# A change to a kernel

A Trainium2 kernel in raw Bass. Each change is traced through the code before it is run; then its result is given, and at the end why.

## The inputs

From the reference program:

~~~python
kernel_name = 'mk_conv_preact_d2_conv_nhwc128_r4_1607e8'
~~~

The reference program's inputs, by name, type and shape:

~~~text
x: float32 [1, 96, 96, 32]
L0_conv_mask: float32 [1, 96, 96]
L0_conv_ln_gamma: float32 [32]
L0_conv_ln_beta: float32 [32]
L0_conv_w_bias: float32 [4, 32]
L0_conv_wq: float32 [4, 32, 32]
L0_conv_wk: float32 [4, 32, 32]
L0_conv_wv: float32 [4, 32, 32]
L0_conv_wg: float32 [4, 32, 32]
L0_conv_bg: float32 [4, 32]
L0_conv_wo: float32 [32, 128]
L0_conv_bo: float32 [32]
L1_conv_mask: float32 [1, 96, 96]
L1_conv_ln_in_w: float32 [32]
L1_conv_ln_in_b: float32 [32]
L1_conv_a_g_w: float32 [32, 32]
L1_conv_a_g_b: float32 [32]
L1_conv_a_p_w: float32 [32, 32]
L1_conv_a_p_b: float32 [32]
L1_conv_b_g_w: float32 [32, 32]
L1_conv_b_g_b: float32 [32]
L1_conv_b_p_w: float32 [32, 32]
L1_conv_b_p_b: float32 [32]
L1_conv_g_w: float32 [32, 32]
L1_conv_g_b: float32 [32]
L1_conv_ln_out_w: float32 [32]
L1_conv_ln_out_b: float32 [32]
L1_conv_z_w: float32 [32, 32]
L1_conv_z_b: float32 [32]
~~~

## The kernel

This version passes the check below. Parts that the changes do not touch are left out, as marked.

~~~python
from contextlib import ExitStack
import concourse.bass as bass
from concourse import mybir
N = 96
C = 32
H = 4
HD = H * C
COPIES = 4
P = 128
TOKENS = N * N
GROUP = 4
BLOCKS = N // GROUP
GN = GROUP * N
CHUNKS = 4
CB = BLOCKS // CHUNKS
BODY = 8
SLOTS = 4
GATES = 3
VALUES = 2
PW = (GATES + VALUES) * C
BANK = 512
QUADS = BLOCKS // 4
FIRST_STACK = 4
STORES = 3
EPS = 1e-5
INF = 1e9
def triangle_kernel(nc, x, mask0, gamma0, beta0, w_bias, wq, wk, wv, wg, bg, wo, bo,
                    mask1, ln_in_w, ln_in_b, a_g_w, a_g_b, a_p_w, a_p_b, b_g_w, b_g_b, b_p_w, b_p_b,
                    g_w, g_b, ln_out_w, ln_out_b, z_w, z_b, out):
    f32 = mybir.dt.float32
    f32r = mybir.dt.float32r
    ALU = mybir.AluOpType
    ACT = mybir.ActivationFunctionType
    AX = mybir.AxisListType
    ctx = ExitStack()
    with ctx:
        def sb(name, shape, dt=f32):
            return ctx.enter_context(nc.sbuf_tensor(name, shape, dt))
        def sem(name):
            return ctx.enter_context(nc.semaphore(name))
        maps = sb("maps", [N, 3, BLOCKS, GROUP, C])
        xt = maps[:, 0]
        res = sb("res", [N, BLOCKS, GROUP, C])
        work = maps[:, 1]
        square = maps[:, 2]
        gate_sb = sb("gate_sb", [N, BLOCKS, GROUP, C])
        x_stack = sb("x_stack", [P, GROUP, BLOCKS, N], f32r)
        ident = sb("ident", [P, P])
# ... lines 49 to 69 left out
        gb = sb("gb", [P, 6])
# ... lines 71 to 82 left out
        members = sb("members", [P, GROUP])
# ... lines 84 to 88 left out
        tri_z = sb("tri_z", [P, GROUP, C])
        tri_b = sb("tri_b", [P, PW + C], f32r)
        rows_hi = sb("rows_hi", [2, PW + C], f32r)
        lo_row = sb("lo_row", [2, 1])
        ones_r = sb("ones_r", [P, N], f32r)
        stat = sb("stat", [P, QUADS + 6])
        tok = sb("tok", [N, 4, BLOCKS, GROUP])
# ... lines 96 to 106 left out
        v_sb = sb("v_sb", [P, 2, GROUP, HD])
        g_sb = sb("g_sb", [HD, 2, GROUP, N])
        o_sb = sb("o_sb", [HD, 2, GROUP, N])
        w_wide2 = g_sb.rearrange("p s f n -> p (s f n)")[:, 0:3 * C * GROUP].rearrange(
            "p (n c f) -> p n c f", n=3, f=GROUP)
        SHARED = max(3 * BLOCKS * N, 2 * C * N + BLOCKS * N)
# ... lines 113 to 117 left out
        x_parts = shared[:, BLOCKS * N:3 * BLOCKS * N].rearrange("p (t b j) -> p t b j", t=2, j=N)
        ab = shared[0:N, 0:2 * C * N].rearrange("k (t h i) -> k t h i", t=2, h=C)
        zn_t = shared[:, 2 * C * N:2 * C * N + BLOCKS * N].rearrange("p (b j) -> p b j", j=N)
        tn_t = zn_t
        blocks_t = square.rearrange("j b f c -> j (b f c)").rearrange("j (b c f) -> j b c f", c=C, f=GROUP)
        squared_d = work.rearrange("j b f c -> j (b f c)").rearrange("j (b c f) -> j b c f", c=C, f=GROUP)
        tri_t = xt
        mask_flat = maps[0:2 * GROUP].rearrange("p t b f c -> p (t b f c)").rearrange(
            "p (b n) -> p b n", b=BLOCKS)
        gates_ab, masked = (probs[:, 2 * t:2 * t + 2].rearrange("j s h k -> j s (h k)")[:, :, 0:GROUP * VALUES * C]
                            .rearrange("j s (f c) -> j s f c", f=GROUP) for t in range(2))
        bias_t = gate_sb[0:GROUP * H].rearrange("p b f c -> p (b f c)")[:, 0:BLOCKS * N].rearrange(
            "p (b j) -> p b j", j=N)
        banks = [ctx.enter_context(nc.psum_tensor(f"bank{n}", [P, BANK], f32)) for n in range(8)]
        bank_ug = banks[0]
        bank_v = banks[1]
        bank_w = banks[7]
# ... lines 135 to 145 left out
        dve_chain = sem("dve_chain")
# ... lines 147 to 165 left out
        var_ready = sem("var_ready")
        root_ready = sem("root_ready")
        centering_ready = sem("centering_ready")
        d_done = sem("d_done")
        d_squared = sem("d_squared")
        normed = sem("normed")
        centered = sem("centered")
        squared = sem("squared")
        tri_normed = sem("tri_normed")
        transposed = sem("transposed")
        x_t_ready = sem("x_t_ready")
        parts_ready = sem("parts_ready")
        stacked = sem("stacked")
        stacked_more = sem("stacked_more")
        bias_mm = sem("bias_mm")
# ... lines 181 to 203 left out
        block_t = sem("block_t")
        zn_ready = sem("zn_ready")
        proj_done = sem("proj_done")
        gates_ready = sem("gates_ready")
        ab_ready = sem("ab_ready")
        tri_done = sem("tri_done")
        tri_copied = sem("tri_copied")
        tn_ready = sem("tn_ready")
        z_done = sem("z_done")
        out_ready = sem("out_ready")
        stored = sem("stored")
        def row(v):
            return v.rearrange("(o c) -> o c", o=1)
        def need(eng, s, value):
            if not isinstance(value, int) or value > 0:
                eng.wait_ge(s, value)
# ... lines 220 to 222 left out
        S_AHEAD, T_BEHIND, PV_BEHIND = 2, 3, 4
        U_AHEAD = 3
        Y_AFTER = 2 * GROUP + 1
        STEPS = N - GROUP + Y_AFTER + 2
        def live(r, m):
            return 0 <= BODY * r + m < N if isinstance(r, int) else True
        def group(r, m):
            return r * (BODY // GROUP) + m // GROUP
        def par(m):
            return (m // GROUP) % 2
        def uses(r, m):
            return r + m // BODY + 1
        def run_steps(eng, step):
            for m in range(BODY):
                step(0, m)
            with eng.Fori(1, N // BODY - 2) as r:
                for m in range(BODY):
                    step(r, m)
            for s in range(N - 2 * BODY, STEPS):
                step(s // BODY, s % BODY)
        BIAS_AFTER = 3
        RAW_EARLY = 4
        def raw_bank(q, layer):
            return (q + 4 * layer) % 8
        PROJECT_AFTER = 3
        W_ALL = 3 * HD + H + 6 + C
        CONSTS = 4
        STAGED = 6
        ZEROED = 4
        WEIGHT_DMAS = 16 * (9 + len(norm_rows))
        WEIGHT2_DMAS = 16 * (3 + len(tri_weights) + len(tri_biases))
        block = ctx.enter_context(nc.Block())
        @block.sync
        def _(sp):
            for f in range(GROUP):
                sp.dma_start(xt[:, :, f, :],
                             x[0, f * BLOCKS:(f + 1) * BLOCKS].rearrange("b j c -> j b c")).then_inc(x_loaded[f], 16)
            for n, v in enumerate(norm_rows):
# ... lines 261 to 266 left out
            for n, v in enumerate(tri_biases):
                sp.dma_start(rows_in[:, n * C:(n + 1) * C], row(v).to_broadcast([2, C])).then_inc(weights2_loaded, 16)
            def stack(at, blocks, done):
                for k in range(COPIES):
                    sp.dma_start(x_stack[k * C:(k + 1) * C, :, bass.ds(at, blocks), :].bitcast(f32).rearrange("c f b j -> c f (b j)"),
                                 x_parts[:, k % 2, bass.ds(at, blocks), :].rearrange("p b j -> p (b j)")).then_inc(done, 16)
# ... lines 273 to 284 left out
            def stage(g, p):
                sp.dma_start(xs[:, p].bitcast(f32),
                             x_stack[:, :, bass.ds(g, 1), :].rearrange("p f b j -> p f (b j)").bitcast(f32)
                             ).then_inc(staged[p], 16)
                sp.dma_start(bias_lo[N:N + 2, p].bitcast(f32).rearrange("t f h k -> t f (h k)"),
                             mask_flat[:, bass.ds(g, 1), :]).then_inc(staged[p], 16)
                for t, split_done in enumerate((u_hi, u_lo)):
                    sp.wait_ge(split_done, g + 1)
                    for k in (2 * t, 2 * t + 1):
                        sp.dma_start(
                            u_st[k * C:(k + 1) * C, p].bitcast(f32).rearrange("c h f k -> c h (f k)"),
                            u_split[:, p, t].bitcast(f32)).then_inc(staged[p], 16)
            def step_sp(r, m):
                if m % GROUP or not live(r, m + GROUP):
                    return
                g = group(r, m) + 1
                need(sp, scores_done, GROUP * (g - 1))
                stage(g, par(m + GROUP))
                if m == 0 and live(r, BODY + GROUP * (FIRST_STACK - 2)):
                    need(sp, stacked_more, 16 * COPIES * r)
                    stack(2 * r + FIRST_STACK, 2, stacked_more)
# ... lines 306 to 318 left out
        def _(pool):
            pool.memset(ident[:, :], 0.0).then_inc(ident_zeroed, 1)
            pool.wait_ge(ident_zeroed, 1)
            pool.affine_select(out=ident[:, :], in_=ident[:, :], compare_op=ALU.not_equal, fill=1.0,
                               base=0, pattern=[[-1, P]], channel_multiplier=1).then_inc(ident_made, 1)
            pool.wait_ge(ident_made, 1)
            zeros = (probs_t[N:P, :, :, :], v_sb[N:P, :, :, :], bias_hi[N:P, :, :].bitcast(f32),
                     bias_lo[N:P, :, :, :, :].bitcast(f32))
            for n, at in enumerate(zeros):
                pool.memset(at, 0.0).then_inc(zeroed, 1)
                pool.wait_ge(zeroed, n + 1)
            pool.wait_ge(weights_loaded, WEIGHT_DMAS)
            over_heads = mask_v[:, None, :].to_broadcast([N, H, N])
            pool.tensor_scalar(mask_v[:, :], mask_in[:, :], -1.0, INF, ALU.add, ALU.mult).then_inc(mask_split, 1)
            pool.wait_ge(mask_split, 1)
            pool.tensor_copy(mask_parts[:, 0].bitcast(f32r), over_heads).then_inc(mask_split, 1)
            pool.wait_ge(mask_split, 2)
            pool.tensor_tensor(mask_parts[:, 1].bitcast(f32r), over_heads, mask_parts[:, 0],
                               ALU.subtract).then_inc(mask_split, 1)
            for f in range(GROUP):
                pool.wait_ge(x_loaded[f], 16)
            for n in range(CHUNKS):
                rows = slice(n * CB, (n + 1) * CB)
                pool.tensor_tensor(res[:, rows], xt[:, rows], bo_row[:, None, None, :].to_broadcast([N, CB, GROUP, C]),
                                   ALU.add).then_inc(biased, 1)
            def normalise(r, m):
                if not live(r, m):
                    return
                pool.wait_ge(rden_ready, BODY * r + m + 1)
                pool.tensor_tensor(probs[:, m % SLOTS], probs[:, m % SLOTS],
                                   rden[:, m, :].unsqueeze(2).to_broadcast([N, H, N]),
                                   ALU.mult).then_inc(probs_ready, 1)
            run_steps(pool, normalise)
        @block.scalar
        def _(act):
            act.dma_start(mask_in[:, :], mask0[0]).then_inc(weights_loaded, 16)
            act.dma_start(wq_in[:, :, :], wq.rearrange("h d c -> d h c")).then_inc(weights_loaded, 16)
            act.dma_start(wk_in[:, :, :], wk.rearrange("h d c -> d h c")).then_inc(weights_loaded, 16)
            act.dma_start(wv_in[:, :], wv.rearrange("h d c -> (h d) c")).then_inc(weights_loaded, 16)
            act.dma_start(wg_in[:, :], wg.rearrange("h d c -> (h d) c")).then_inc(weights_loaded, 16)
            act.dma_start(wb_in[:, :], w_bias).then_inc(weights_loaded, 16)
            act.dma_start(wo_in[:, :], wo).then_inc(weights_loaded, 16)
            act.dma_start(bg_col[:, :], bg.rearrange("h (d o) -> (h d) o", o=1)).then_inc(weights_loaded, 16)
            act.dma_start(bo_row[:, :], row(bo).to_broadcast([N, C])).then_inc(weights_loaded, 16)
            def raw_copy(q, layer):
                act.wait_ge(raw_transposed, QUADS * layer + q + 1)
                act.activation(raw_t[:, 4 * q:4 * q + 4].rearrange("p b j -> p (b j)"),
                               banks[raw_bank(q, layer)][:, 0:GN], ACT.Copy,
                               accum_out=stat[:, q:q + 1]).then_inc(raw_copied, 1)
            def load_table(n, function):
                act.activation(table[:, n:n + 1], ident[0:1, 0:1], function)
            def norm_front(layer):
                for q in range(layer and RAW_EARLY, QUADS):
                    raw_copy(q, layer)
                if not layer:
                    first_weights()
                act.wait_ge(mean_ready, layer + 1)
                act.activation(squares_t, raw_t, ACT.Square, bias=stat[:, QUADS + 1:QUADS + 2],
                               accum_out=stat[:, QUADS + 2:QUADS + 3]).then_inc(chan_squared, 1)
                if not layer:
                    first_copies()
                act.wait_ge(var_ready, 2 * layer + 1)
                act.activation(stat[:, QUADS + 4:QUADS + 5], stat[:, QUADS + 3:QUADS + 4],
                               ACT.Sqrt).then_inc(root_ready, 1)
                for q in range(QUADS):
                    act.wait_ge(d_done, QUADS * layer + q + 1)
                    act.activation(squared_d[:, 4 * q:4 * q + 4].rearrange("j b c f -> j (b c f)"),
                                   banks[q][0:N, :], ACT.Square).then_inc(d_squared, 1)
                    if not layer and q < GROUP:
                        second_diagonals(q)
                act.wait_ge(var_ready, 2 * layer + 2)
                act.activation(tok[:, 2], tok[:, 1], ACT.Sqrt).then_inc(root_ready, 1)
            def first_weights():
                act.wait_ge(weights_loaded, WEIGHT_DMAS)
                act.activation(wq_in[:, :, :], wq_in[:, :, :], ACT.Copy, scale=float(C) ** -0.5).then_inc(wq_scaled, 1)
                act.activation(w_wide[0:H], wb_in[:, :].unsqueeze(2).to_broadcast([H, C, GROUP]), ACT.Copy)
                act.activation(norm_wide[:, :, :], norm_in[:, :].unsqueeze(2).to_broadcast([6, C, GROUP]),
                               ACT.Copy).then_inc(widened, 1)
            def first_copies():
                act.wait_ge(prep_mm, 1)
                act.activation(w_all[:, :], bank_w[:, 0:W_ALL], ACT.Copy).then_inc(prep_copied, 1)
                act.wait_ge(weights2_loaded, WEIGHT2_DMAS)
                for n, w in enumerate((tri_in[:, :], tri_in2[:, :], wz_in[:, :])):
                    rows = w.shape[0]
                    act.activation(w_wide2[0:rows, n], w.unsqueeze(2).to_broadcast([rows, C, GROUP]),
                                   ACT.Copy).then_inc(widened, 1)
            def second_diagonals(f):
                of = members[:, f:f + 1]
                act.wait_ge(prep2_mm, 1)
                act.activation(tri_g[:, f, :], bank_w[:, 0:GATES * C], ACT.Copy, scale=of)
                act.activation(tri_v[:, f, :], bank_w[:, GATES * C:PW], ACT.Copy, scale=of)
                act.activation(tri_z[:, f, :], bank_w[:, PW:PW + C], ACT.Copy, scale=of)
                if f == GROUP - 1:
                    act.activation(mask1_t[:, :], bank_w[0:N, PW + C:PW + C + N], ACT.Copy).then_inc(prep2_copied, 1)
# ... lines 413 to 432 left out
            def high_part(g, p):
                act.wait_ge(u_done, g + 1)
                act.activation(u_split[:, p, 0], bank_ug[:, 0:GN], ACT.Copy).then_inc(u_hi, 1)
# ... lines 436 to 452 left out
            def gate_of(g, p):
                act.wait_ge(g_done, g + 1)
                act.activation(g_sb[:, p].rearrange("p i q -> p (i q)"), bank_ug[:, 0:GN], ACT.Tanh,
                               scale=0.5, bias=bg_half[:, 0:1]).then_inc(g_ready, 1)
# ... lines 457 to 469 left out
            def zn_copy(q):
                act.wait_ge(transposed, QUADS + q + 1)
                act.activation(zn_t[:, 4 * q:4 * q + 4, :].rearrange("p b j -> p (b j)"), banks[6 + q % 2][:, 0:GN],
                               ACT.Identity, scale=gb[:, 2:3], bias=gb[:, 3:4]).then_inc(zn_ready, 1)
            for q in range(PROJECT_AFTER + 1):
                zn_copy(q)
            for b in range(BLOCKS):
                if b and b % 4 == 0 and b // 4 + PROJECT_AFTER < QUADS:
                    zn_copy(b // 4 + PROJECT_AFTER)
                act.wait_ge(proj_done, 2 * b + 1)
                need(act, ab_ready, b - 1)
                gates = banks[b % 2][0:N, 0:GATES * HD].rearrange("p (f c) -> p f c", f=GROUP)
                act.activation(gates_ab[:, b % 2], gates[:, :, 0:2 * C], ACT.Sigmoid).then_inc(gates_ready, 1)
                act.activation(gate_sb[:, b], gates[:, :, 2 * C:3 * C], ACT.Sigmoid).then_inc(gates_ready, 1)
            for b in range(C // GROUP):
                act.wait_ge(tri_done, b + 1)
                act.activation(tri_t[:, :, :, b * GROUP:(b + 1) * GROUP].rearrange("p b f h -> p h f b"),
                               banks[4 + b % 4][0:N, 0:GN].rearrange("p (h f b) -> p h f b", h=GROUP, f=GROUP),
                               ACT.Copy).then_inc(tri_copied, 1)
            for n in range(CHUNKS):
                act.wait_ge(centered, n + 1)
                act.activation(square[:, n * CB:(n + 1) * CB], work[:, n * CB:(n + 1) * CB],
                               ACT.Square).then_inc(squared, 1)
            act.wait_ge(var_ready, 5)
            act.activation(tok[:, 2], tok[:, 1], ACT.Sqrt).then_inc(root_ready, 1)
        @block.vector
        def _(dve):
            chain = [0]
            def link(ins):
                chain[0] += 1
                ins.then_inc(dve_chain, 1)
                dve.wait_ge(dve_chain, chain[0])
            def split(dst, hi, src, lows):
                return dve.scalar_tensor_tensor(dst, hi.bitcast(f32), lows, src, ALU.mult, ALU.add)
            for k in range(COPIES):
# ... lines 505 to 522 left out
            def norm_front(src, layer):
                def by_channel(n):
                    return stat[:, QUADS + n:QUADS + n + 1]
                dve.wait_ge(raw_copied, QUADS * (layer + 1))
                dve.tensor_reduce(by_channel(0), stat[:, 0:QUADS], AX.X, ALU.add).then_inc(chan_total, 1)
                dve.wait_ge(chan_mm, 2 * layer + 1)
                dve.tensor_scalar(by_channel(1), bank_stat[:, 0:1], -1.0, None, ALU.mult).then_inc(mean_ready, 1)
                dve.wait_ge(mean_ready, layer + 1)
                dve.tensor_scalar(centered_t, raw_t, by_channel(1), None, ALU.add).then_inc(chan_centered, 1)
                dve.wait_ge(chan_mm, 2 * layer + 2)
                dve.tensor_scalar(by_channel(3), bank_stat[:, 1:2], EPS, None, ALU.add).then_inc(var_ready, 1)
                dve.wait_ge(root_ready, 2 * layer + 1)
                link(dve.reciprocal(by_channel(5), by_channel(4)))
                dve.tensor_scalar(centering_r[:, :, :], centering[:, :, :], by_channel(5), None,
                                  ALU.mult).then_inc(centering_ready, 1)
                if not layer:
                    weight_stacks()
                for q in range(QUADS):
                    at = slice(4 * q, 4 * q + 4)
                    dve.wait_ge(d_squared, QUADS * layer + q + 1)
                    ins = dve.tensor_reduce(tok[:, 0, at], squared_d[:, at].rearrange("j b c f -> j b f c"),
                                            AX.X, ALU.add)
                link(ins)
                inverse_root(2 * layer + 1)
                for q in range(QUADS):
                    at = slice(4 * q, 4 * q + 4)
                    dve.tensor_tensor(blocks_t[:, at], banks[q][0:N, :].rearrange("j (b c f) -> j b c f", c=C, f=GROUP),
                                      tok[:, 3, at].unsqueeze(2).to_broadcast([N, 4, C, GROUP]),
                                      ALU.mult).then_inc(normed, 1)
            def inverse_root(before):
                dve.tensor_scalar(tok[:, 1], tok[:, 0], 1.0 / C, EPS, ALU.mult, ALU.add).then_inc(var_ready, 1)
                dve.wait_ge(root_ready, before + 1)
                link(dve.reciprocal(tok[:, 3], tok[:, 2]))
            def weight_stacks():
                dve.wait_ge(prep_copied, 1)
                link(dve.tensor_copy(w_hi[:, :], w_all[:, 0:3 * HD]))
                for n, dst in enumerate((wa_st, wv_st, wg_st)):
                    to = dst[:, :] if n else dst[:, :].rearrange("p (c h) -> p h c", h=H)
                    hi, w = (t[:, n * HD:(n + 1) * HD] for t in (w_hi, w_all))
                    if not n:
                        hi, w = (v.rearrange("p (h c) -> p h c", h=H) for v in (hi, w))
                    split(to, hi, w, lo_w[:, 0:1]).then_inc(stacks_made, 1)
            def chunk(n):
                return slice(n * CB, (n + 1) * CB)
            def over_channels(v):
                return v.unsqueeze(3).to_broadcast([N, CB, GROUP, C])
            def layer_norm(src):
                for n in range(CHUNKS):
                    link(dve.tensor_reduce(tok[:, 3, chunk(n)], src[:, chunk(n)], AX.X, ALU.add))
                    link(dve.tensor_scalar(tok[:, 1, chunk(n)], tok[:, 3, chunk(n)], 1.0 / C, None, ALU.mult))
                    dve.tensor_tensor(work[:, chunk(n)], src[:, chunk(n)], over_channels(tok[:, 1, chunk(n)]),
                                      ALU.subtract).then_inc(centered, 1)
                for n in range(CHUNKS):
                    dve.wait_ge(squared, n + 1)
                    ins = dve.tensor_reduce(tok[:, 0, chunk(n)], square[:, chunk(n)], AX.X, ALU.add)
                link(ins)
                inverse_root(4)
                for n in range(CHUNKS):
                    dve.tensor_tensor(blocks_t[:, chunk(n)].rearrange("j b c f -> j b f c"), work[:, chunk(n)],
                                      over_channels(tok[:, 3, chunk(n)]), ALU.mult).then_inc(tri_normed, 1)
            norm_front(xt, 0)
            for b in range(QUADS):
                at = slice(4 * b, 4 * b + 4)
                dve.wait_ge(x_t_ready, b + 1)
                link(dve.tensor_copy(x_parts[:, 0, at, :].bitcast(f32r), x_t[:, at, :]))
                dve.tensor_tensor(x_parts[:, 1, at, :].bitcast(f32r), x_t[:, at, :], x_parts[:, 0, at, :],
                                  ALU.subtract).then_inc(parts_ready, 1)
            dve.wait_ge(weights2_loaded, WEIGHT2_DMAS)
            link(dve.tensor_copy(rows_hi[:, :], rows_in[:, :]))
            split(tri_b[0:2, :], rows_hi[:, :], rows_in[:, :], lo_row[:, 0:1]).then_inc(rows_split, 1)
            def low_part(g, p):
                dve.wait_ge(u_hi, g + 1)
                dve.tensor_tensor(u_split[:, p, 1], bank_ug[:, 0:GN], u_split[:, p, 0].bitcast(f32),
                                  ALU.subtract).then_inc(u_lo, 1)
# ... lines 597 to 606 left out
            def minus_max(r, m):
                dve.wait_ge(scores_done, BODY * r + m + 1)
                dve.tensor_reduce(neg_max[:, m % BODY, :],
                                  bank_s[m % 4][0:N, 0:H * N].rearrange("p (h k) -> p h k", h=H),
                                  AX.X, ALU.max, negate=True).then_inc(max_ready, 1)
# ... lines 612 to 652 left out
            for b in range(BLOCKS):
                dve.wait_ge(gates_ready, 2 * b + 1)
                link(dve.tensor_tensor(
                    masked[:, b % 2], gates_ab[:, b % 2],
                    mask1_t[:, :].rearrange("k (f b) -> k f b", f=GROUP)[:, :, b:b + 1]
                    .to_broadcast([N, GROUP, VALUES * C]), ALU.mult))
                dve.wait_ge(proj_done, 2 * b + 2)
                dve.tensor_tensor(
                    ab.rearrange("k t h (f b) -> k f (t h) b", f=GROUP)[:, :, :, b],
                    banks[2 + b % 2][0:N, 0:VALUES * HD].rearrange("p (f c) -> p f c", f=GROUP),
                    masked[:, b % 2], ALU.mult).then_inc(ab_ready, 1)
            dve.wait_ge(tri_copied, C // GROUP)
            layer_norm(tri_t)
            for b in range(QUADS):
                dve.wait_ge(block_t, b + 1)
                dve.tensor_scalar(tn_t[:, 4 * b:4 * b + 4, :].rearrange("p b j -> p (b j)"), banks[b % 4][:, 0:GN],
                                  gb[:, 4:5], gb[:, 5:6], ALU.mult, ALU.add).then_inc(tn_ready, 1)
            for b in range(QUADS):
                at = slice(4 * b, 4 * b + 4)
                dve.wait_ge(z_done, b + 1)
                link(dve.tensor_tensor(square[:, at], banks[4 + b % 4][0:N, :].rearrange("p (b f c) -> p b f c", f=GROUP, c=C),
                                       gate_sb[:, at], ALU.mult))
                dve.tensor_tensor(square[:, at], square[:, at], res[:, at], ALU.add).then_inc(out_ready, 1)
        @block.tensor
        def _(pe):
            pe.wait_ge(ident_made, 1)
            def fourfold(bank, at, w, moving):
                for k in range(COPIES):
                    mm = pe.matmul(bank[k * C:(k + 1) * C, at], w, moving, start=True, stop=True)
                return mm
            def wide(w):
                return w.rearrange("p c f -> p (c f)")
            def raw_transposes(src, q, layer):
                for n in range(4):
                    mm = pe.transpose(banks[raw_bank(q, layer)][:, n * N:(n + 1) * N],
                                      src[:, 4 * q + n].rearrange("j f c -> j (f c)"), ident[0:N, 0:N])
                mm.then_inc(raw_transposed, 1)
            def norm_front(src, layer):
                for q in range(layer and RAW_EARLY, QUADS):
                    raw_transposes(src, q, layer)
                mean = averaging[:, :, :].rearrange("p f c -> p (f c)")
                pe.wait_ge(chan_total, layer + 1)
                pe.matmul(bank_stat[:, 0:1], mean, stat[:, QUADS:QUADS + 1], start=True, stop=True).then_inc(chan_mm, 1)
                if not layer:
                    first_weights()
                pe.wait_ge(chan_squared, layer + 1)
                pe.matmul(bank_stat[:, 1:2], mean, stat[:, QUADS + 2:QUADS + 3],
                          start=True, stop=True).then_inc(chan_mm, 1)
                if not layer:
                    second_weights()
                pe.wait_ge(centering_ready, layer + 1)
                for q in range(QUADS):
                    for n in range(4):
                        mm = pe.matmul(banks[q][0:N, n * HD:(n + 1) * HD], centered_t[:, 4 * q + n, :],
                                       centering_r[:, :, :].rearrange("p c f -> p (c f)"), start=True, stop=True)
                    mm.then_inc(d_done, 1)
            def block_transposes(q, layer, read):
                pe.wait_ge(normed, QUADS * layer + q + 1)
                need(pe, read, q - 1)
                for n in range(4):
                    mm = pe.transpose(banks[6 + q % 2][:, n * N:(n + 1) * N],
                                      blocks_t[:, 4 * q + n].rearrange("p c f -> p (c f)"), ident[0:N, 0:N])
                mm.then_inc(transposed, 1)
            def first_weights():
                pe.wait_ge(weights_loaded, WEIGHT_DMAS)
                pe.wait_ge(wq_scaled, 1)
                for h in range(H):
                    fourfold(bank_w, slice(h * C, (h + 1) * C), wk_in[:, h, :], wq_in[:, h, :])
                fourfold(bank_w, slice(HD, 2 * HD), wv_in[:, :], ident[:, :])
                fourfold(bank_w, slice(2 * HD, 3 * HD), wg_in[:, :], ident[:, :])
                pe.wait_ge(widened, 1)
                pe.transpose(bank_w[:, 3 * HD:3 * HD + H], wide(w_wide[0:H]), ident[0:H, 0:H])
                pe.transpose(bank_w[:, 3 * HD + H:3 * HD + H + 6], wide(norm_wide[:, :, :]), ident[0:6, 0:6])
                pe.transpose(bank_w[:, 3 * HD + H + 6:W_ALL], wo_in[:, :], ident[0:C, 0:C]).then_inc(prep_mm, 1)
            def second_weights():
                pe.wait_ge(prep_copied, 1)
                for n, (at, rows) in enumerate(((0, HD), (HD, C), (HD + C, C))):
                    pe.wait_ge(widened, n + 2)
                    pe.transpose(bank_w[:, at:at + rows], wide(w_wide2[0:rows, n]), ident[0:rows, 0:rows])
                pe.transpose(bank_w[0:N, PW + C:PW + C + N], mask1_in[:, :], ident[0:N, 0:N]).then_inc(prep2_mm, 1)
# ... lines 733 to 748 left out
            def x_block(g):
                return x_stack[:, :, bass.ds(g, 1), :].rearrange("p f b j -> p f (b j)")
            def u_projection(g):
                need(pe, u_lo, g)
                need(pe, g_ready, g - 2)
                pe.matmul(bank_ug[:, 0:GN], wa_st[:, :], x_block(g), start=True, stop=True).then_inc(u_done, 1)
            def scores_of(r, m):
                g, p, i = group(r, m), par(m), m % GROUP
                if i == 0:
                    pe.wait_ge(staged[p], 16 * STAGED * uses(r, m))
                need(pe, exp_done, BODY * r + m - 3)
                scores = bank_s[m % 4][0:N, 0:H * N]
                pe.matmul(scores, xs[:, p, i, :], u_st[:, p, :, i, :], start=True, stop=False)
                pe.matmul(scores, ident_r[:, :], bias_hi[:, :, :].rearrange("p h k -> p (h k)"),
                          start=False, stop=False)
                pe.matmul(scores, ident_r[:, :], bias_lo[:, p, i].rearrange("p h k -> p (h k)"),
                          start=False, stop=True).then_inc(scores_done, 1)
# ... lines 766 to 835 left out
            def project(b):
                need(pe, gates_ready, 2 * b - 2)
                need(pe, ab_ready, b - 1)
                for bank, w, at, width in ((banks[b % 2], tri_g, 0, GATES * C),
                                           (banks[2 + b % 2], tri_v, GATES * C, VALUES * C)):
                    to = bank[0:N, 0:GROUP * width]
                    pe.matmul(to, ones_r[:, :], tri_b[:, None, at:at + width].to_broadcast([P, GROUP, width]),
                              start=True, stop=False)
                    pe.matmul(to, zn_t[:, b, :], w[:, :, :].rearrange("p f c -> p (f c)"),
                              start=False, stop=True).then_inc(proj_done, 1)
            pe.wait_ge(rows_split, 1)
            for q in range(QUADS + PROJECT_AFTER):
                if q < QUADS:
                    block_transposes(q, 1, zn_ready)
                if q >= PROJECT_AFTER:
                    pe.wait_ge(zn_ready, q - PROJECT_AFTER + 1)
                    for b in range(4 * (q - PROJECT_AFTER), 4 * (q - PROJECT_AFTER) + 4):
                        project(b)
            pe.wait_ge(ab_ready, BLOCKS)
            for b in range(C // GROUP):
                need(pe, tri_copied, b - 3)
                for n in range(GROUP):
                    h = b * GROUP + n
                    mm = pe.matmul(banks[4 + b % 4][0:N, n * N:(n + 1) * N], ab[:, 1, h, :], ab[:, 0, h, :],
                                   start=True, stop=True)
                mm.then_inc(tri_done, 1)
            for b in range(QUADS):
                pe.wait_ge(tri_normed, (4 * b + 3) // CB + 1)
                need(pe, tn_ready, b - 3)
                for n in range(4):
                    mm = pe.transpose(banks[b % 4][:, n * N:(n + 1) * N],
                                      blocks_t[:, 4 * b + n].rearrange("p c f -> p (c f)"), ident[0:N, 0:N])
                mm.then_inc(block_t, 1)
            for b in range(QUADS):
                pe.wait_ge(tn_ready, b + 1)
                need(pe, out_ready, b - 3)
                for n in range(4):
                    at = banks[4 + b % 4][0:N, n * HD:(n + 1) * HD]
                    pe.matmul(at, ones_r[:, :], tri_b[:, None, PW:PW + C].to_broadcast([P, GROUP, C]),
                              start=True, stop=False)
                    mm = pe.matmul(at, tn_t[:, 4 * b + n, :], tri_z[:, :, :].rearrange("p f c -> p (f c)"),
                                   start=False, stop=True)
                mm.then_inc(z_done, 1)
_INS = ["x", "L0_conv_mask", "L0_conv_ln_gamma", "L0_conv_ln_beta", "L0_conv_w_bias", "L0_conv_wq",
        "L0_conv_wk", "L0_conv_wv", "L0_conv_wg", "L0_conv_bg", "L0_conv_wo", "L0_conv_bo", "L1_conv_mask",
        "L1_conv_ln_in_w", "L1_conv_ln_in_b", "L1_conv_a_g_w", "L1_conv_a_g_b", "L1_conv_a_p_w",
        "L1_conv_a_p_b", "L1_conv_b_g_w", "L1_conv_b_g_b", "L1_conv_b_p_w", "L1_conv_b_p_b", "L1_conv_g_w",
        "L1_conv_g_b", "L1_conv_ln_out_w", "L1_conv_ln_out_b", "L1_conv_z_w", "L1_conv_z_b"]
def kernel(**inputs):
# ... lines 885 to 890 left out
    for name in _INS:
        a = _np.ascontiguousarray(inputs[name])
        arrays[f"in_{name}"] = a
        args.append(nc.dram_tensor(f"in_{name}", a.shape, _mybir.dt.from_np(a.dtype), kind="ExternalInput").ap())
    args.append(nc.dram_tensor("out_y", inputs["x"].shape, _mybir.dt.float32, kind="ExternalOutput").ap())
# ... lines 896 to 899 left out
~~~

## The check

Each version is built for the chip and then run in the instruction-level simulator with its race detector on. The run must end, and the outputs must be finite and agree with the reference within bounds. A version can fail by a data race, a semaphore race, a deadlock, NaN or inf, wrong values, a read of memory that it has not written, or a refusal by the build. The simulator fills memory that was never written with NaN and refuses most reads of bytes that still belong to an earlier tile.

## Change 1, to the kernel above

~~~diff
--- before.py
+++ after.py
@@ -20,6 +20,7 @@
 PW = (GATES + VALUES) * C
 BANK = 512
 QUADS = BLOCKS // 4
+TRI_BANKS = C // GROUP
 FIRST_STACK = 4
 STORES = 3
 EPS = 1e-5
@@ -121,7 +122,18 @@
         tn_t = zn_t
         blocks_t = square.rearrange("j b f c -> j (b f c)").rearrange("j (b c f) -> j b c f", c=C, f=GROUP)
         squared_d = work.rearrange("j b f c -> j (b f c)").rearrange("j (b c f) -> j b c f", c=C, f=GROUP)
-        tri_t = xt
+        def by_blocks(v):
+            return v.rearrange("j b f c -> j (b f c)").rearrange("j (b c f) -> j b c f", c=C, f=GROUP)
+        tri_t, tri_centered, tri_squares = by_blocks(xt), by_blocks(work), by_blocks(square)
+        tri_sums = o_sb[0:N].rearrange("j s f n -> j (s f n)")[:, 0:TRI_BANKS * N].rearrange(
+            "j (n t) -> j n t", n=TRI_BANKS)
+        free = g_sb.rearrange("p s f n -> p (s f n)")
+        z_const = free[0:N, 0:HD]
+        z_centering = free[:, HD:2 * HD]
+        z_scaled = free[:, 2 * HD:3 * HD]
+        z_centered = free[:, 3 * HD:4 * HD]
+        beta_wide = free[:, 4 * HD:4 * HD + N]
+        gate_const = v_sb[0:N].rearrange("j s i c -> j s (i c)").rearrange("j s (b f c) -> j s b f c", f=GROUP, c=C)
         mask_flat = maps[0:2 * GROUP].rearrange("p t b f c -> p (t b f c)").rearrange(
             "p (b n) -> p b n", b=BLOCKS)
         gates_ab, masked = (probs[:, 2 * t:2 * t + 2].rearrange("j s h k -> j s (h k)")[:, :, 0:GROUP * VALUES * C]
@@ -171,7 +183,12 @@
         normed = sem("normed")
         centered = sem("centered")
         squared = sem("squared")
-        tri_normed = sem("tri_normed")
+        z_prepared = sem("z_prepared")
+        z_prep_mm = sem("z_prep_mm")
+        z_prep_copied = sem("z_prep_copied")
+        gate_scaled = sem("gate_scaled")
+        const_gated = sem("const_gated")
+        root_inverted = sem("root_inverted")
         transposed = sem("transposed")
         x_t_ready = sem("x_t_ready")
         parts_ready = sem("parts_ready")
@@ -251,6 +268,12 @@
         ZEROED = 4
         WEIGHT_DMAS = 16 * (9 + len(norm_rows))
         WEIGHT2_DMAS = 16 * (3 + len(tri_weights) + len(tri_biases))
+        def z_bank(q):
+            return banks[4 + q] if q < 4 else banks[q - 2]
+        def scale_gates(eng, q):
+            at = slice(4 * q, 4 * q + 4)
+            return eng.tensor_tensor(gate_sb[:, at], gate_sb[:, at],
+                                     tok[:, 3, at].unsqueeze(3).to_broadcast([N, 4, GROUP, C]), ALU.mult)
         block = ctx.enter_context(nc.Block())
         @block.sync
         def _(sp):
@@ -349,6 +372,18 @@
                                    rden[:, m, :].unsqueeze(2).to_broadcast([N, H, N]),
                                    ALU.mult).then_inc(probs_ready, 1)
             run_steps(pool, normalise)
+            pool.wait_ge(z_prep_copied, 1)
+            for q in range(QUADS):
+                at = slice(4 * q, 4 * q + 4)
+                pool.wait_ge(gates_ready, 2 * (4 * q + 4))
+                constant = z_const.rearrange("j (f c) -> j f c", f=GROUP)[:, None, :, :].to_broadcast([N, 4, GROUP, C])
+                pool.tensor_tensor(gate_const[:, q % 2], gate_sb[:, at], constant, ALU.mult).then_inc(const_gated, 1)
+                pool.wait_ge(const_gated, 2 * q + 1)
+                pool.tensor_tensor(res[:, at], res[:, at], gate_const[:, q % 2], ALU.add).then_inc(const_gated, 1)
+                pool.wait_ge(const_gated, 2 * q + 2)
+            pool.wait_ge(root_inverted, 1)
+            for q in range(1, QUADS):
+                scale_gates(pool, q).then_inc(gate_scaled, 1)
         @block.scalar
         def _(act):
             act.dma_start(mask_in[:, :], mask0[0]).then_inc(weights_loaded, 16)
@@ -386,6 +421,10 @@
                                    banks[q][0:N, :], ACT.Square).then_inc(d_squared, 1)
                     if not layer and q < GROUP:
                         second_diagonals(q)
+                if layer:
+                    act.wait_ge(z_prep_mm, 1)
+                    act.activation(z_centered, bank_w[:, 0:HD], ACT.Copy)
+                    act.activation(z_const, bank_w[0:N, HD:2 * HD], ACT.Copy).then_inc(z_prep_copied, 1)
                 act.wait_ge(var_ready, 2 * layer + 2)
                 act.activation(tok[:, 2], tok[:, 1], ACT.Sqrt).then_inc(root_ready, 1)
             def first_weights():
@@ -481,15 +520,20 @@
                 gates = banks[b % 2][0:N, 0:GATES * HD].rearrange("p (f c) -> p f c", f=GROUP)
                 act.activation(gates_ab[:, b % 2], gates[:, :, 0:2 * C], ACT.Sigmoid).then_inc(gates_ready, 1)
                 act.activation(gate_sb[:, b], gates[:, :, 2 * C:3 * C], ACT.Sigmoid).then_inc(gates_ready, 1)
-            for b in range(C // GROUP):
+            for b in range(TRI_BANKS):
                 act.wait_ge(tri_done, b + 1)
-                act.activation(tri_t[:, :, :, b * GROUP:(b + 1) * GROUP].rearrange("p b f h -> p h f b"),
+                act.activation(tri_t[:, :, b * GROUP:(b + 1) * GROUP, :].rearrange("p b h f -> p h f b"),
                                banks[4 + b % 4][0:N, 0:GN].rearrange("p (h f b) -> p h f b", h=GROUP, f=GROUP),
                                ACT.Copy).then_inc(tri_copied, 1)
-            for n in range(CHUNKS):
-                act.wait_ge(centered, n + 1)
-                act.activation(square[:, n * CB:(n + 1) * CB], work[:, n * CB:(n + 1) * CB],
-                               ACT.Square).then_inc(squared, 1)
+            for q in range(QUADS):
+                act.wait_ge(block_t, q + 1)
+                act.activation(tn_t[:, 4 * q:4 * q + 4, :].rearrange("p b j -> p (b j)"), banks[q % 4][:, 0:GN],
+                               ACT.Copy).then_inc(tn_ready, 1)
+                n = q - 1
+                if 0 <= n < CHUNKS:
+                    act.wait_ge(centered, n + 1)
+                    act.activation(tri_squares[:, n * CB:(n + 1) * CB], tri_centered[:, n * CB:(n + 1) * CB],
+                                   ACT.Square).then_inc(squared, 1)
             act.wait_ge(var_ready, 5)
             act.activation(tok[:, 2], tok[:, 1], ACT.Sqrt).then_inc(root_ready, 1)
         @block.vector
@@ -537,6 +581,8 @@
                                   ALU.mult).then_inc(centering_ready, 1)
                 if not layer:
                     weight_stacks()
+                else:
+                    z_preparation()
                 for q in range(QUADS):
                     at = slice(4 * q, 4 * q + 4)
                     dve.wait_ge(d_squared, QUADS * layer + q + 1)
@@ -553,6 +599,12 @@
                 dve.tensor_scalar(tok[:, 1], tok[:, 0], 1.0 / C, EPS, ALU.mult, ALU.add).then_inc(var_ready, 1)
                 dve.wait_ge(root_ready, before + 1)
                 link(dve.reciprocal(tok[:, 3], tok[:, 2]))
+            def z_preparation():
+                dve.scalar_tensor_tensor(z_centering.rearrange("p (c f) -> p c f", f=GROUP),
+                                         members[:, None, :].to_broadcast([P, C, GROUP]), -1.0 / C,
+                                         ident[:, :].rearrange("p (c f) -> p c f", f=GROUP), ALU.mult, ALU.add)
+                dve.tensor_scalar(z_scaled, tri_z[:, :, :].rearrange("p f c -> p (f c)"), gb[:, 4:5], None, ALU.mult)
+                dve.tensor_copy(beta_wide, gb[:, 5:6].to_broadcast([P, N])).then_inc(z_prepared, 1)
             def weight_stacks():
                 dve.wait_ge(prep_copied, 1)
                 link(dve.tensor_copy(w_hi[:, :], w_all[:, 0:3 * HD]))
@@ -564,22 +616,29 @@
                     split(to, hi, w, lo_w[:, 0:1]).then_inc(stacks_made, 1)
             def chunk(n):
                 return slice(n * CB, (n + 1) * CB)
-            def over_channels(v):
-                return v.unsqueeze(3).to_broadcast([N, CB, GROUP, C])
-            def layer_norm(src):
+            def tri_deviations():
+                for n in range(TRI_BANKS):
+                    dve.wait_ge(tri_copied, n + 1)
+                    ins = dve.tensor_reduce(tri_sums[:, n].rearrange("j (b f) -> j b f", f=GROUP),
+                                            tri_t[:, :, n * GROUP:(n + 1) * GROUP, :].rearrange("j b c f -> j b f c"),
+                                            AX.X, ALU.add)
+                link(ins)
+                link(dve.tensor_reduce(tok[:, 3].rearrange("j b f -> j (b f)"), tri_sums.rearrange("j n t -> j t n"),
+                                       AX.X, ALU.add))
+                link(dve.tensor_scalar(tok[:, 1], tok[:, 3], 1.0 / C, None, ALU.mult))
                 for n in range(CHUNKS):
-                    link(dve.tensor_reduce(tok[:, 3, chunk(n)], src[:, chunk(n)], AX.X, ALU.add))
-                    link(dve.tensor_scalar(tok[:, 1, chunk(n)], tok[:, 3, chunk(n)], 1.0 / C, None, ALU.mult))
-                    dve.tensor_tensor(work[:, chunk(n)], src[:, chunk(n)], over_channels(tok[:, 1, chunk(n)]),
+                    mean = tok[:, 1, chunk(n)].unsqueeze(2).to_broadcast([N, CB, C, GROUP])
+                    dve.tensor_tensor(tri_centered[:, chunk(n)], tri_t[:, chunk(n)], mean,
                                       ALU.subtract).then_inc(centered, 1)
                 for n in range(CHUNKS):
                     dve.wait_ge(squared, n + 1)
-                    ins = dve.tensor_reduce(tok[:, 0, chunk(n)], square[:, chunk(n)], AX.X, ALU.add)
+                    ins = dve.tensor_reduce(tok[:, 0, chunk(n)],
+                                            tri_squares[:, chunk(n)].rearrange("j b c f -> j b f c"), AX.X, ALU.add)
                 link(ins)
-                inverse_root(4)
-                for n in range(CHUNKS):
-                    dve.tensor_tensor(blocks_t[:, chunk(n)].rearrange("j b c f -> j b f c"), work[:, chunk(n)],
-                                      over_channels(tok[:, 3, chunk(n)]), ALU.mult).then_inc(tri_normed, 1)
+                dve.tensor_scalar(tok[:, 1], tok[:, 0], 1.0 / C, EPS, ALU.mult, ALU.add).then_inc(var_ready, 1)
+                dve.wait_ge(root_ready, 5)
+                dve.reciprocal(tok[:, 3], tok[:, 2]).then_inc(root_inverted, 1)
+                dve.wait_ge(root_inverted, 1)
             norm_front(xt, 0)
             for b in range(QUADS):
                 at = slice(4 * b, 4 * b + 4)
@@ -661,16 +720,15 @@
                     ab.rearrange("k t h (f b) -> k f (t h) b", f=GROUP)[:, :, :, b],
                     banks[2 + b % 2][0:N, 0:VALUES * HD].rearrange("p (f c) -> p f c", f=GROUP),
                     masked[:, b % 2], ALU.mult).then_inc(ab_ready, 1)
-            dve.wait_ge(tri_copied, C // GROUP)
-            layer_norm(tri_t)
-            for b in range(QUADS):
-                dve.wait_ge(block_t, b + 1)
-                dve.tensor_scalar(tn_t[:, 4 * b:4 * b + 4, :].rearrange("p b j -> p (b j)"), banks[b % 4][:, 0:GN],
-                                  gb[:, 4:5], gb[:, 5:6], ALU.mult, ALU.add).then_inc(tn_ready, 1)
-            for b in range(QUADS):
-                at = slice(4 * b, 4 * b + 4)
-                dve.wait_ge(z_done, b + 1)
-                link(dve.tensor_tensor(square[:, at], banks[4 + b % 4][0:N, :].rearrange("p (b f c) -> p b f c", f=GROUP, c=C),
+            tri_deviations()
+            dve.wait_ge(const_gated, 2 * QUADS)
+            link(scale_gates(dve, 0))
+            for q in range(QUADS):
+                at = slice(4 * q, 4 * q + 4)
+                dve.wait_ge(z_done, q + 1)
+                need(dve, gate_scaled, q)
+                link(dve.tensor_tensor(square[:, at],
+                                       z_bank(q)[0:N, :].rearrange("p (b f c) -> p b f c", f=GROUP, c=C),
                                        gate_sb[:, at], ALU.mult))
                 dve.tensor_tensor(square[:, at], square[:, at], res[:, at], ALU.add).then_inc(out_ready, 1)
         @block.tensor
@@ -706,9 +764,18 @@
                         mm = pe.matmul(banks[q][0:N, n * HD:(n + 1) * HD], centered_t[:, 4 * q + n, :],
                                        centering_r[:, :, :].rearrange("p c f -> p (c f)"), start=True, stop=True)
                     mm.then_inc(d_done, 1)
+                if layer:
+                    pe.wait_ge(z_prepared, 1)
+                    z_weights = tri_z[:, :, :].rearrange("p f c -> p (f c)")
+                    pe.matmul(bank_w[:, 0:HD], z_centering, z_scaled, start=True, stop=True)
+                    pe.matmul(bank_w[0:N, HD:2 * HD], ones_r[:, :],
+                              tri_b[:, None, PW:PW + C].to_broadcast([P, GROUP, C]), start=True, stop=False)
+                    pe.matmul(bank_w[0:N, HD:2 * HD], beta_wide, z_weights, start=False, stop=True).then_inc(z_prep_mm, 1)
             def block_transposes(q, layer, read):
                 pe.wait_ge(normed, QUADS * layer + q + 1)
                 need(pe, read, q - 1)
+                if layer and q == 1:
+                    pe.wait_ge(z_prep_copied, 1)
                 for n in range(4):
                     mm = pe.transpose(banks[6 + q % 2][:, n * N:(n + 1) * N],
                                       blocks_t[:, 4 * q + n].rearrange("p c f -> p (c f)"), ident[0:N, 0:N])
@@ -852,30 +919,28 @@
                     for b in range(4 * (q - PROJECT_AFTER), 4 * (q - PROJECT_AFTER) + 4):
                         project(b)
             pe.wait_ge(ab_ready, BLOCKS)
-            for b in range(C // GROUP):
+            for b in range(TRI_BANKS):
                 need(pe, tri_copied, b - 3)
                 for n in range(GROUP):
                     h = b * GROUP + n
                     mm = pe.matmul(banks[4 + b % 4][0:N, n * N:(n + 1) * N], ab[:, 1, h, :], ab[:, 0, h, :],
                                    start=True, stop=True)
                 mm.then_inc(tri_done, 1)
-            for b in range(QUADS):
-                pe.wait_ge(tri_normed, (4 * b + 3) // CB + 1)
-                need(pe, tn_ready, b - 3)
-                for n in range(4):
-                    mm = pe.transpose(banks[b % 4][:, n * N:(n + 1) * N],
-                                      blocks_t[:, 4 * b + n].rearrange("p c f -> p (c f)"), ident[0:N, 0:N])
-                mm.then_inc(block_t, 1)
-            for b in range(QUADS):
-                pe.wait_ge(tn_ready, b + 1)
-                need(pe, out_ready, b - 3)
-                for n in range(4):
-                    at = banks[4 + b % 4][0:N, n * HD:(n + 1) * HD]
-                    pe.matmul(at, ones_r[:, :], tri_b[:, None, PW:PW + C].to_broadcast([P, GROUP, C]),
-                              start=True, stop=False)
-                    mm = pe.matmul(at, tn_t[:, 4 * b + n, :], tri_z[:, :, :].rearrange("p f c -> p (f c)"),
-                                   start=False, stop=True)
-                mm.then_inc(z_done, 1)
+            pe.wait_ge(tri_copied, TRI_BANKS)
+            for q in range(QUADS + PROJECT_AFTER - 1):
+                if q < QUADS:
+                    need(pe, tn_ready, q - 3)
+                    for n in range(4):
+                        mm = pe.transpose(banks[q % 4][:, n * N:(n + 1) * N],
+                                          tri_t[:, 4 * q + n].rearrange("p c f -> p (c f)"), ident[0:N, 0:N])
+                    mm.then_inc(block_t, 1)
+                z = q - PROJECT_AFTER + 1
+                if z >= 0:
+                    pe.wait_ge(tn_ready, z + 1)
+                    for n in range(4):
+                        mm = pe.matmul(z_bank(z)[0:N, n * HD:(n + 1) * HD], tn_t[:, 4 * z + n, :], z_centered,
+                                       start=True, stop=True)
+                    mm.then_inc(z_done, 1)
 _INS = ["x", "L0_conv_mask", "L0_conv_ln_gamma", "L0_conv_ln_beta", "L0_conv_w_bias", "L0_conv_wq",
         "L0_conv_wk", "L0_conv_wv", "L0_conv_wg", "L0_conv_bg", "L0_conv_wo", "L0_conv_bo", "L1_conv_mask",
         "L1_conv_ln_in_w", "L1_conv_ln_in_b", "L1_conv_a_g_w", "L1_conv_a_g_b", "L1_conv_a_p_w",
~~~

### Trace

1. The diff, hunk by hunk.
- Constants: `TRI_BANKS` = 32/4 = 8.
- Views: `tri_t`, `tri_centered`, `tri_squares` become (b c f) views of `xt`, `work`, `square`. `tri_sums` lies in `o_sb`. `z_const`, `z_centering`, `z_scaled`, `z_centered`, `beta_wide` lie in `g_sb`, and `gate_const` in `v_sb`.
- Semaphores: `tri_normed` goes; `z_prepared`, `z_prep_mm`, `z_prep_copied`, `gate_scaled`, `const_gated`, `root_inverted` come.
- Helpers: `z_bank` (banks 4..7, then 2, 3) and `scale_gates` (`gate_sb` times `tok[:, 3]`).
- Pool: adds constant times gate into `res`, then scales gates for q = 1..5.
- ACT: two copies out of bank 7 in layer 1; new `tri_t` layout; `tn_t` copies and squares interleaved.
- DVE: `z_preparation`, `tri_deviations`, new tail.
- PE: three matmuls into bank 7, a wait in `block_transposes`, transposes of raw `tri_t` interleaved with z matmuls.

2. Sizes. `g_sb` holds 2*4*96 = 768 floats per partition; the last view ends at 512+96 = 608, and the five ranges are disjoint. `tri_sums` needs 8*96 = 768, exactly `o_sb`. Each `v_sb` slot has 4*128 = 512 = 4*4*32. Nothing grows in SBUF, and all views are float32.

3. Algebra. `members[p, f]` scales `tri_z` per member, so partition p = c*4+f matches the "(c f)" transposes. `z_centering` = ident - members/32 within one f, a symmetric matrix. As stationary operand it gives centered(gamma * Wz). Then `tn_t.T @ z_centered` is (tri - mean)*gamma*Wz, because centering the weights over c subtracts the token's mean. The constant is `ones_r`·`tri_b` + `beta_wide.T @ tri_z` = bias + beta*Wz, in (f c) order. Output = z*(gate*rstd) + (res + gate*const). This equals the old expression.

4. Are `g_sb`, `o_sb`, `v_sb` free when overwritten? Their attention uses are partly left out. `z_preparation` runs after `centering_ready` of layer 1, behind `dve.wait_ge(raw_copied, QUADS * (layer + 1))`, so after every raw block of the layer-1 input, which needs the attention output finished. PE's reads of `v_sb` precede its `z_prep_mm`, which ACT waits for, and Pool waits for `z_prep_copied`. `tri_sums` comes later still. On the printed chain no old reader remains.

5. Does PE read `tri_b` too early? `pe.wait_ge(rows_split, 1)` stands after the layer-1 front, while the new matmul reads `tri_b` inside it. The write of `tri_b[0:2]` is on DVE before the attention loop, and PE first passes `pe.wait_ge(z_prepared, 1)`, incremented by a much later DVE instruction. The Trainium skill, PSUM page, calls the VectorE queue strict FIFO, and the increment fires on completion. The write is covered. `tri_z` was written by ACT in layer 0; DVE has since waited for later ACT results (`root_ready`). The writer of `gb` is left out; nothing printed puts it after this point.

6. Bank 7 in layer 1. `raw_bank(3, 1)` = 7, read by ACT under `raw_copied`, which DVE awaits before `chan_total`, which PE awaits. The d matmuls use banks 0..5. `bank_stat`'s bank is not printed, but its last read precedes `centering_ready`, which PE waits for. Within the bank the first matmul fills columns 0..127 as a finished group; the second, with `start=True` at 128..255, clears bits and not data (the Trainium skill on PSUM); the third accumulates onto 128..255. The next use of bank 7 is `block_transposes` q = 1, after `pe.wait_ge(z_prep_copied, 1)`.

7. Could that wait close a cycle? ACT reaches `z_prep_mm` after 6 `d_squared`, which need only PE's d matmuls. PE needs `z_prepared`, issued by DVE before its `d_squared` waits. ACT then does the square root at `var_ready` 4, DVE normalises, and PE goes on. No edge points back.

8. Pool. q = 0 waits `gates_ready` 8, the second increment of b = 3; q = 5 waits 48, b = 23. The multiply raises `const_gated` to 2q+1, awaited before the add into `res`; the add gives 2q+2, awaited before the next trip. The final `const_gated` is 12, and DVE waits for `2 * QUADS` = 12 before it scales quad 0 or reads `res`. Pool touches only SBUF. Pool's scaling waits for `root_inverted`; DVE reads quad q after `gate_scaled` >= q, the increments being q = 1..5 in order. Quad 0 is DVE's own and linked.

9. `tri_t` layout. ACT writes `[:, :, 4b:4b+4, :]` as p h f b: [96, 4, 4, 24], the source [96, 384] split (h f b) with token f*24+b, as before. Three free dims on each side. `tri_sums[:, n]` reduces over the four c into [96, 24, 4]; the second reduce over n gives 96 sums into `tok[:, 3]` in (b f) order, and the mean broadcasts as [96, 6, 32, 4]. Each dependent read is linked.

10. Removed `tri_normed` and the changed tail on PE. `pe.wait_ge(tri_copied, 8)` covers `tri_t`, and also ACT's read of bank 1 for the last gate, which `ab_ready` alone would leave open. Transposes: q = 0..3 into banks 0..3; q = 4 needs `tn_ready` 1 (bank 0), q = 5 needs 2 (bank 1). z = q-2: z = 0 at q = 2 waits `tn_ready` 1 and writes bank 4, whose tri contents were copied. z = 4 at q = 6 waits 5 and writes bank 2, read at `tn_ready` 3; z = 5 waits 6 and writes bank 3, read at 4. No z bank is used twice, so dropping the `out_ready` wait loses nothing.

11. ACT and DVE in the tail. ACT at q = 1..4 waits `centered` 1..4; DVE produces these from `tri_copied` alone. DVE's `squared` waits 1..4 follow. `var_ready` stands at 4 after layer 1 and reaches 5; `root_ready` likewise. PE at q = 5 needs only `tn_ready` up to 3 by then, so ACT's `block_t` 6 arrives. No wait is starved.

12. Overlaps on `square` and `work`. ACT writes `tri_squares` after it has waited for all 12 `transposed`, so PE no longer reads `blocks_t`. DVE writes `square[:, at]` in the tail after `squared` 4 and its own reduces; PE now transposes `tri_t`, not `square`. `work` was last read by DVE itself in layer 1. `tn_t` overwrites `zn_t` after `block_t`, which PE raises after its projections.

13. Do removed names survive elsewhere? `tri_normed`, `layer_norm`, `over_channels` have no printed use left; kernel, step_act, step_dve and step_pe are partly left out, and nothing shown points to a use there.

14. Weighing: no fault was found. The riskiest new access is PE's read of `tri_b` ahead of `rows_split`, closed by `pe.wait_ge(z_prepared, 1)`; next is the reuse of bank 7, closed by the `z_prep_copied` wait at q = 1. The forecast is a pass, with the remaining doubt in the omitted lines.

Verdict before the run: it passes the check (chance of passing: 88 in 100).

### Result

The version passed the check.

## Why change 1 passed

A near version failed with a data race:

~~~text
RaceCondition: Single-core race (core 0)
WRITE(gate_sb) without proper synchronization with prior op READ(gate_sb) which is Pool instruction #115, but this WRITE is only synchronized with Pool instructions through #114.
Prior Instruction I-393 :  PL TensorTensor wait:S[gates_ready]>=8 out=[dt.float32@v_sb_set:[[1024, 96], [1, 512]]] in=[dt.float32@gate_sb_set:[[3072, 96], [1, 512]], dt.float32@g_sb_set:[[768, 96], [0, 4], [1, 128]]] op=AluOpType.mult  update:S[const_gated]++1
[cut]
~~~

From that version to this one:

~~~diff
--- before.py
+++ after.py
@@ -722,12 +722,10 @@
                     masked[:, b % 2], ALU.mult).then_inc(ab_ready, 1)
             tri_deviations()
+            dve.wait_ge(const_gated, 2 * QUADS)
             link(scale_gates(dve, 0))
             for q in range(QUADS):
                 at = slice(4 * q, 4 * q + 4)
                 dve.wait_ge(z_done, q + 1)
-                if q:
-                    dve.wait_ge(gate_scaled, q)
-                else:
-                    dve.wait_ge(const_gated, 2 * QUADS)
+                need(dve, gate_scaled, q)
                 link(dve.tensor_tensor(square[:, at],
                                        z_bank(q)[0:N, :].rearrange("p (b f c) -> p b f c", f=GROUP, c=C),
~~~

The easiest place to break is quad 0 of `gate_sb`. Pool reads it for the constant term (`pool.tensor_tensor(gate_const[:, q % 2], gate_sb[:, at], constant, ALU.mult)`), while DVE overwrites the same 4*4*32 = 512 values per partition in place with `link(scale_gates(dve, 0))`. From its gate loop on, DVE's earlier waits concern ACT, PE and DVE itself, and none orders it after that Pool read. `dve.wait_ge(const_gated, 2 * QUADS)` does: Pool raises `const_gated` twice per quad, so 12 means that all six multiplies and adds are complete. It also covers the later reads of `res`.

In the near version that wait stood inside the loop, in the `else` branch, after the scaling. The message names the prior read: I-393, with `S[gates_ready]>=8` and 512 elements of `gate_sb`, which is Pool's q = 0 multiply. The write's own entry is cut, but the only write of `gate_sb` that the moved wait newly precedes is `scale_gates(dve, 0)`, and with that move the race is gone. The rule, from the message, is that a write needs a synchronisation with the earlier read by another engine.

Quads 1 to 5 are scaled by Pool itself after its last `const_gated` wait, and DVE reads them behind `need(dve, gate_scaled, q)`.

On a chip. No chip run of this version is shown, and a pass in the simulator leaves that open.

The trace in hindsight. The forecast was right. Step 8 decided it: it counts `const_gated` to 12 and notes that DVE waits for it "before it scales quad 0 or reads `res`", the exact order the near version lacked. Step 14 ranked the read of `tri_b` as the riskiest access, whereas the near version broke on `gate_sb`. Steps 4, 5, 6 and 13 rested partly on left-out lines: the attention reads, the writer of `gb`, the bank of `bank_stat`, and surviving uses of removed names. The simulator pass settles these for the checker.

To carry over. When a change makes one engine rewrite a buffer in place while another engine still reads it, check that the wait on the reader's semaphore stands before the write, and not only before the later use of the result.
